# A change to a kernel

A Trainium2 kernel in Tile. Each change is traced through the code before it is run; then its result is given, and at the end why.

## The inputs

From the reference program:

~~~python
kernel_name = 'mk_recurrent_d2_jaxref_r8_d990b6'
~~~

The reference program's inputs, by name, type and shape:

~~~text
L0_attn_x: float32 [8, 1024, 128]
L0_attn_time_mix_k: float32 [1, 1, 128]
L0_attn_time_mix_v: float32 [1, 1, 128]
L0_attn_time_mix_r: float32 [1, 1, 128]
L0_attn_time_decay: float32 [16, 8]
L0_attn_time_first: float32 [16, 8]
L0_attn_Wk: float32 [128, 128]
L0_attn_Wv: float32 [128, 128]
L0_attn_Wr: float32 [128, 128]
L0_attn_Wo: float32 [128, 128]
L0_attn_ln_g: float32 [128]
L0_attn_ln_b: float32 [128]
L0_ffn_w_gate: float32 [352, 128]
L0_ffn_w_up: float32 [352, 128]
L0_ffn_w_down: float32 [128, 352]
L1_attn_Wq: float32 [1024, 128]
L1_attn_Wk: float32 [1024, 128]
L1_attn_Wv: float32 [1024, 128]
L1_attn_wq_conv: float32 [1024, 1, 4]
L1_attn_wk_conv: float32 [1024, 1, 4]
L1_attn_wv_conv: float32 [1024, 1, 4]
L1_attn_Wfa: float32 [128, 128]
L1_attn_Wfb: float32 [1024, 128]
L1_attn_Wb: float32 [8, 128]
L1_attn_Wga: float32 [128, 128]
L1_attn_Wgb: float32 [1024, 128]
L1_attn_A_log: float32 [8]
L1_attn_dt_bias: float32 [8, 128]
L1_attn_o_norm_w: float32 [128]
L1_attn_Wo: float32 [128, 1024]
L1_ffn_W1: float32 [4, 128, 512]
L1_ffn_b1: float32 [4, 512]
L1_ffn_W2: float32 [4, 512, 128]
L1_ffn_b2: float32 [4, 128]
L1_ffn_Wg: float32 [128, 4]
L1_ffn_bg: float32 [4]
~~~

## The kernel

This version passes the check below. Parts that the changes do not touch are left out, as marked.

~~~python
from contextlib import ExitStack
import concourse.bass as bass
import concourse.tile as tile
from concourse import mybir
from concourse._compat import with_exitstack
F32 = mybir.dt.float32
I32 = mybir.dt.int32
AF = mybir.ActivationFunctionType
ALU = mybir.AluOpType
AX = mybir.AxisListType
PSUM = bass.MemoryType.PSUM
DRAM = bass.MemoryType.DRAM
P = 128
NBP = 4
NC4 = 4
H = 8
LN_EPS = 1e-5
FI = 352
FCH = ((0, 128), (128, 128), (256, 96))
class K:
    def __init__(self, tc):
        self.tc = tc
        self.nc = tc.nc
    def t(self, pool, shape, tag, dt=F32):
        return pool.tile(shape, dt, name=tag, tag=tag)
def make_ident(nc, ident):
    nc.gpsimd.memset(ident, 0.0)
    nc.gpsimd.affine_select(out=ident, in_=ident, pattern=[[-1, P]], compare_op=ALU.not_equal,
                            fill=1.0, base=0, channel_multiplier=1)
def rsqrt(k, pool, v, n, tag):
    nc = k.nc
    y = k.t(pool, [P, n], tag + "_y")
    t = k.t(pool, [P, n], tag + "_nt")
    nc.vector.tensor_scalar(out=y.bitcast(I32), in0=v.bitcast(I32), scalar1=1, scalar2=None, op0=ALU.logical_shift_right)
    nc.vector.tensor_scalar(out=y.bitcast(I32), in0=y.bitcast(I32), scalar1=-1, scalar2=0x5F3759DF, op0=ALU.mult, op1=ALU.add)
    for _ in range(3):
        nc.gpsimd.tensor_tensor(out=t, in0=y, in1=y, op=ALU.mult)
        nc.gpsimd.tensor_tensor(out=t, in0=t, in1=v, op=ALU.mult)
        nc.gpsimd.tensor_scalar(out=t, in0=t, scalar1=-0.5, scalar2=1.5, op0=ALU.mult, op1=ALU.add)
        nc.gpsimd.tensor_tensor(out=y, in0=y, in1=t, op=ALU.mult)
    return y
# ... lines 42 to 60 left out
def load_weights(k, I, cst, c0, tmp, ps):
# ... lines 62 to 64 left out
    ld = nc.sync.dma_start
    def w(name, shape, src=None, eng=None, pool=None):
        a = k.t(pool or cst, shape, name)
        (eng or nc.sync).dma_start(out=a, in_=src if src is not None else I[name])
        return a
# ... lines 70 to 78 left out
    dexp = k.t(c0, [P, 1], "dexp")
    nc.scalar.activation(out=dexp, in_=td, func=AF.Exp)
    nc.vector.tensor_copy(k.decay, dexp.to_broadcast([P, 256]))
    k.tf = w("tf", [P, 1], pool=c0)
    lngb = w("lngb", [P, 2], pool=c0)
    wo = w("wo0T", [P, P], pool=c0)
# ... lines 85 to 90 left out
    k.bo0 = k.t(c0, [P, P], "bo0")
    nc.scalar.copy(k.bo0, pb[:, :P])
    nc.vector.tensor_scalar(out=wo, in0=wo, scalar1=lngb[:, 0:1], scalar2=None, op0=ALU.mult)
    pm = k.t(ps, [P, 512], "g")
    nc.tensor.matmul(pm[:, :P], lhsT=ones, rhs=wo, start=True, stop=True)
    k.wo0 = k.t(c0, [P, P], "wo0")
    nc.vector.tensor_tensor(out=k.wo0, in0=wo, in1=pm[:, :P], op=ALU.subtract)
    k.wgq = k.t(c0, [P, 2, FI], "wgq")
    for i, nm in enumerate(("wgate", "wup")):
        for o, n in FCH:
            r = k.t(tmp, [P, P], "wraw")[:n]
# ... lines 102 to 104 left out
            nc.tensor.transpose(pt[:, :n], r, k.ident[:n, :n])
            nc.scalar.copy(k.wgq[:, i, o:o + n], pt[:, :n])
    r = k.t(tmp, [P, FI], "wdraw")
    nc.sync.dma_start(out=r, in_=I["wdown"])
    quant(k, tmp, r, r, FI // 16, "wq22")
    k.wdq = k.t(c0, [P, 3, P], "wdq")
    for i, (o, n) in enumerate(FCH):
        pt = k.t(ps, [P, 512], "g")
        nc.tensor.transpose(pt[:n, :P], r[:, o:o + n], k.ident)
        nc.scalar.copy(k.wdq[:n, i, :], pt[:n, :P])
    k.cw = w("conv", [P, 2, H, 4])
    k.wfa = w("wfaT", [P, P])
    k.wfb = w("wfbT", [P, 1024])
    k.wb = w("wbT", [P, H])
    k.wga = w("wgaT", [P, P])
    al = w("alog", [P, H], I["alog"].to_broadcast([P, H]))
    k.negA = k.t(cst, [P, H], "negA")
    nc.scalar.activation(out=k.negA, in_=al, func=AF.Exp)
    nc.vector.tensor_scalar(out=k.negA, in0=k.negA, scalar1=-1.0, scalar2=None, op0=ALU.mult)
    k.dt = w("dt", [P, H])
    k.onw = w("onw", [P, 1])
# ... lines 126 to 129 left out
def value_weights(k, I, D, pool):
    nc = k.nc
    for i in range(4):
        wv = k.t(pool, [P, 256], "wv0")
        nc.sync.dma_start(out=wv, in_=I["wqkvT"][:, 2, 256 * i:256 * i + 256])
        cv = k.t(pool, [P, 4, 256], "cv0")
        nc.sync.dma_start(out=cv, in_=I["convv"][:, :, 256 * i:256 * i + 256].to_broadcast([P, 4, 256]))
        nc.vector.tensor_tensor(out=cv, in0=cv, in1=wv.unsqueeze(1).to_broadcast([P, 4, 256]), op=ALU.mult)
        nc.sync.dma_start(out=D["wv"][i], in_=cv)
def layer0(k, I, D, ctx):
    tc, nc = k.tc, k.nc
    wk = ctx.enter_context(tc.tile_pool(name="p1", bufs=2))
    st1 = ctx.enter_context(tc.tile_pool(name="p1s", bufs=2))
    ps = ctx.enter_context(tc.tile_pool(name="ps1", bufs=8, space=PSUM))
# ... lines 144 to 147 left out
    G = lambda: k.t(ps, [P, 512], "g")
    for bp in range(NBP):
        prev = None
        for c in range(NC4):
            g = bp * 4 + c
# ... lines 153 to 158 left out
            if c == 0:
                nc.vector.memset(xnT[:, :, 0:1], 0.0)
            else:
                nc.vector.tensor_copy(xnT[:, :, 0:1], prev["xnT"][:, :, 256:257])
            pt = G()
            for j in range(4):
                nc.tensor.transpose(pt[:, P * j:P * j + P], xn[:, j, :], k.ident)
            nc.scalar.copy(xnT[:, :, 1:257], pt.rearrange("p (b t) -> p b t", b=2))
            pr = []
            for i in range(3):
                q = G()
                q3 = q.rearrange("p (b t) -> p b t", b=2)
                nc.tensor.matmul(q3, lhsT=k.w0a[:, i, :], rhs=xnT[:, :, 1:257], start=True, stop=False)
                nc.tensor.matmul(q3, lhsT=k.w0b[:, i, :], rhs=xnT[:, :, 0:256], start=False, stop=True)
                pr.append(q)
            kk = k.t(wk, [P, 512], "k0")
            nc.scalar.copy(kk, pr[0])
            kv = k.t(wk, [P, 512], "kv0")
            nc.vector.tensor_tensor(out=kv, in0=pr[1], in1=kk, op=ALU.mult)
            sc = k.t(wk, [P, 2, 256], "scan")
            for b in range(2):
                nc.vector.tensor_tensor_scan(
                    out=sc[:, b, :], data0=k.decay, data1=kv[:, 256 * b:256 * b + 256],
                    initial=0.0 if c == 0 else prev["scan"][:, b, 255:256], op0=ALU.mult, op1=ALU.add)
            o = k.t(wk, [P, 512], "o0")
            nc.vector.scalar_tensor_tensor(out=kv, in0=kv, scalar=k.tf[:, 0:1], in1=sc.rearrange("p b t -> p (b t)"),
                                           op0=ALU.mult, op1=ALU.add)
            nc.vector.tensor_tensor(out=o, in0=kv, in1=pr[2], op=ALU.mult)
            prev = {"xnT": xnT, "scan": sc}
            po = G()
# ... lines 189 to 191 left out
            vo = k.t(st1, [P, 4], "vo")
            nc.vector.tensor_scalar(out=vo, in0=mv[:, :, 1], scalar1=LN_EPS, scalar2=None, op0=ALU.add)
            rs = rsqrt(k, st1, vo, 4, "rso")
            pw = G()
# ... lines 196 to 205 left out
            xqT = k.t(wk, [P, 512], "xqT")
            nc.scalar.copy(xqT, px)
            h = k.t(wk, [P, 4, FI], "h0")
            for j in range(4):
                pg, pu = G(), G()
                nc.tensor.matmul(pg[:, :FI], lhsT=xqT[:, P * j:P * j + P], rhs=k.wgq[:, 0, :], start=True, stop=True)
                nc.tensor.matmul(pu[:, :FI], lhsT=xqT[:, P * j:P * j + P], rhs=k.wgq[:, 1, :], start=True, stop=True)
                nc.scalar.activation(out=h[:, j, :], in_=pg[:, :FI], func=AF.Silu)
                nc.vector.tensor_tensor(out=h[:, j, :], in0=h[:, j, :], in1=pu[:, :FI], op=ALU.mult)
            hv = h.rearrange("p j f -> p (j f)")
            quant(k, wk, hv, hv, 4 * FI // 16, "qh")
            hT = k.t(wk, [P, 4, 3, P], "hT")
            for j in range(4):
                ph = G()
                for i, (f, n) in enumerate(FCH):
                    nc.tensor.transpose(ph[:n, P * i:P * i + P], h[:, j, f:f + n], k.ident)
                nc.scalar.copy(hT[:, j, 0:2, :], ph[:, 0:256].rearrange("p (i t) -> p i t", i=2))
                nc.scalar.copy(hT[:96, j, 2, :], ph[:96, 256:384])
            pd = G()
            for j in range(4):
                for i, (f, n) in enumerate(FCH):
                    nc.tensor.matmul(pd[:, P * j:P * j + P], lhsT=hT[:n, j, i, :], rhs=k.wdq[:n, i, :],
                                     start=(i == 0), stop=(i == 2))
            gg = k.t(wk, [P, 512], "g0")
            nc.scalar.activation(out=gg, in_=pd, func=AF.Silu)
            sv = s.rearrange("p j c -> p (j c)")
            nc.vector.tensor_mul(gg, gg, sv)
            x2 = k.t(wk, [P, 4, P], "x2")
            nc.vector.tensor_tensor(out=x2.rearrange("p j c -> p (j c)"), in0=gg,
                                    in1=xg.rearrange("p j c -> p (j c)"), op=ALU.add)
            nc.sync.dma_start(out=D["x2"][g], in_=x2)
            xn2 = layernorm(k, st1, wk, x2, "ln2")
            pt = G()
            for j in range(4):
                nc.tensor.transpose(pt[:, P * j:P * j + P], xn2[:, j, :], k.ident)
            xp = k.t(wk, [P, 2, 256], "xp1")
            nc.scalar.copy(xp.rearrange("p b t -> p (b t)"), pt)
            nc.sync.dma_start(out=D["xTp"][:, 2 * bp:2 * bp + 2, 3 + 256 * c:3 + 256 * c + 256], in_=xp)
def stats(k, pool, srcs, tag):
    nc = k.nc
    n = len(srcs)
    st = k.t(pool, [P, n, 6], tag + "_st")
    mv = k.t(pool, [P, n, 2], tag + "_mv")
    for j, s in enumerate(srcs):
        nc.vector.bn_stats(out=st[:, j, :], in_=s)
        nc.vector.bn_aggr(out=mv[:, j, :], in_=st[:, j, :])
    return mv
def layernorm(k, pool, wk, x, tag):
    nc = k.nc
    mv = stats(k, pool, [x[:, j, :] for j in range(4)], tag)
    v = k.t(pool, [P, 4], tag + "_v")
    nc.vector.tensor_scalar(out=v, in0=mv[:, :, 1], scalar1=LN_EPS, scalar2=None, op0=ALU.add)
    rs = rsqrt(k, pool, v, 4, tag)
    xn = k.t(wk, [P, 4, P], tag + "_xn")
    for j in range(4):
        nc.vector.tensor_scalar(out=xn[:, j, :], in0=x[:, j, :], scalar1=mv[:, j, 0:1], scalar2=rs[:, j:j + 1],
                                op0=ALU.subtract, op1=ALU.mult)
    return xn
def view(a, off, dims):
    return bass.AP(tensor=a.tensor, offset=a.offset + off, ap=[a.ap[0], *dims])
class Attn:
    def __init__(self, k, I, D, out, ctx):
        self.k, self.I, self.D, self.out = k, I, D, out
        tc, nc = k.tc, k.nc
        E = ctx.enter_context
        pool = lambda name, bufs, **kw: E(tc.tile_pool(name=name, bufs=bufs, **kw))
        self.sb = pool("sb", 1)
        self.pj = pool("pj", 1, space=PSUM)
        self.lv = pool("lv", 2, space=PSUM)
        self.gp = pool("gp", 4, space=PSUM)
        self.dr = pool("dr2", 2, space=DRAM)
        self.S = [self.t([P, H, P], "S%d" % b) for b in range(2)]
        self.vf = [self.t([P, 8, P], "vf%d" % i) for i in range(2)]
        self.af = [self.t([P, 8, P], "af%d" % i) for i in range(2)]
        self.vt = self.t([P, 8, 64], "vt")
        self.vb = self.t([P, 1024], "vb")
        self.U = self.t([P, 1024], "U")
        for a in self.vf + self.af + [self.vt, self.vb, self.U]:
            nc.gpsimd.memset(a, 0.0)
        nc.gpsimd.memset(self.vb[:, 0:1024:33], 1.0)
        self.nv = 0
        self.last = None
    def t(self, shape, tag, bufs=1):
        return self.sb.tile(shape, F32, name=tag, tag=tag, bufs=bufs)
    def G(self):
        return self.k.t(self.gp, [P, 512], "g")
    def tab(self, inst):
        if self.last is not None:
            self.k.tc.add_manual_dep(inst.ins, self.last.name,
                                     mybir.DependencyInfo(mybir.DependencyClass.NoSync, mybir.DependencyReason.DATA),
                                     reason="table order")
        self.last = inst.ins
    def run(self, batches):
        nx = self.prep(batches[0])
        for i in range(4):
            self.keys(nx, i)
            self.decays(nx, i)
            self.levels(nx, i)
        self.solve(nx)
        for n, g in enumerate(batches):
            cur, nx = nx, None
            if n + 1 < len(batches):
                nx = self.prep(batches[n + 1])
            for i in range(4):
                self.merge(cur, i)
                self.values(cur, i)
                if nx:
                    self.keys(nx, i)
                self.state(cur, i)
                if nx:
                    self.decays(nx, i)
                    self.levels(nx, i)
                self.output(cur, i)
            if nx:
                self.solve(nx)
            self.experts(cur)
    def prep(self, g):
        k, nc = self.k, self.k.nc
        bp, c = g // 4, g % 4
        B = {"g": g}
        xp = B["xp"] = self.t([P, 2, 260], "xp", 2)
        nc.sync.dma_start(out=xp, in_=self.D["xTp"][:, 2 * bp:2 * bp + 2, 256 * c:256 * c + 260])
        fa = B["fa"] = self.t([P, 512], "fa")
        pf = self.G()
        nc.tensor.matmul(pf.rearrange("p (b t) -> p b t", b=2), lhsT=k.wfa, rhs=xp[:, :, 4:260], start=True, stop=True)
        nc.scalar.copy(fa, pf)
        pb = self.G()
        for j in range(4):
            nc.tensor.matmul(pb[:, 8 * j:8 * j + 8], lhsT=self.tok(xp, j), rhs=k.wb, start=True, stop=True)
        be = B["beta"] = self.t([P, 4, H], "beta", 2)
        bv = be.rearrange("p j h -> p (j h)")
        self.tab(nc.scalar.activation(out=bv, in_=pb[:, :32], func=AF.Sigmoid))
        B["ssk"] = self.t([P, H, 4], "ssk", 2)
        B["ssq"] = self.t([P, H, 4], "ssq", 2)
        dt = lambda shape, tag: self.k.t(self.dr, shape, tag)
        B["dM"] = dt([4, 8, 4, 32, 162], "dM")
        B["dB"] = dt([4, P, 8, 96], "dB")
        B["dK"] = dt([4, P, 8, P], "dK")
        B["pairs"] = [{} for _ in range(4)]
        return B
    @staticmethod
    def tok(xp, j, shift=0):
        o = 3 - shift + P * (j % 2)
        return xp[:, j // 2, o:o + P]
    def keys(self, B, i):
        k, nc = self.k, self.k.nc
        V = nc.vector
        r = B["pairs"][i]
        F = r["F"] = self.t([P, 2, 2, 512], "F", 5)
        M = r["M"] = self.t([P, 8, 162], "M")
        w2 = self.t([P, 2, 256], "wqk", 2)
        nc.sync.dma_start(out=w2, in_=self.I["wqkvT"][:, 0:2, 256 * i:256 * i + 256])
        for hl in range(2):
            h = 2 * i + hl
            for n in range(2):
                q = 1 - n
                pp = k.t(self.pj, [P, 2, 512], "pj")
                for b in range(2):
                    nc.tensor.matmul(pp[:, b, :259], lhsT=w2[:, q, P * hl:P * hl + P], rhs=B["xp"][:, b, 0:259], start=True, stop=True)
                yt = self.t([P, 512], "y", 3)
                y = yt.rearrange("p (b t) -> p b t", b=2)
                w = k.cw[:, q, h, :]
                nc.scalar.activation(out=y, in_=pp[:, :, 3:259], func=AF.Copy, scale=w[:, 3:4])
                for j in range(3):
                    V.scalar_tensor_tensor(out=y, in0=pp[:, :, j:j + 256], scalar=w[:, j:j + 1], in1=y, op0=ALU.mult, op1=ALU.add)
                self.tab(nc.scalar.activation(out=F[:, n, hl, :], in_=yt, func=AF.Silu))
        for hl in range(2):
            h = 2 * i + hl
            pk, pq = self.G(), self.G()
            for j in range(4):
                cs = slice(P * j, P * j + P)
                nc.tensor.transpose(pk[:, cs], F[:, 0, hl, cs], k.ident)
                nc.tensor.transpose(pq[:, cs], F[:, 1, hl, cs], k.ident)
            kn = self.t([P, 512], "kn")
            nc.scalar.copy(kn, pk)
            jk = self.t([P, P], "junk")
            jd = self.t([P, P], "junkd")
            for j in range(4):
                cs = slice(P * j, P * j + P)
                nc.scalar.activation(out=jk, in_=pk[:, cs], func=AF.Square, accum_out=B["ssk"][:, h, j:j + 1])
                nc.scalar.activation(out=jk, in_=pq[:, cs], func=AF.Square, accum_out=B["ssq"][:, h, j:j + 1])
                V.scalar_tensor_tensor(out=jd, in0=pq[:, cs], scalar=1.0, in1=kn[:, cs], op0=ALU.mult,
                                       op1=ALU.mult, accum_out=M[:, 4 * hl + j, 161:162])
        v = self.t([P, 8], "kv_v", 2)
        V.tensor_scalar(out=v, in0=B["ssk"][:, 2 * i:2 * i + 2, :].rearrange("p h j -> p (h j)"), scalar1=128e-6,
                        scalar2=None, op0=ALU.add)
        rv = self.t([P, 8], "kv_r", 2)
        V.reciprocal(rv, v)
        V.tensor_tensor(out=M[:, :, 80].rearrange("p (h j) -> p h j", h=2), in0=rv.rearrange("p (h j) -> p h j", h=2),
                        in1=B["beta"][:, :, 2 * i:2 * i + 2].rearrange("p j h -> p h j"), op=ALU.mult)
        y = rsqrt(k, self.sb, v, 8, "kv")
        ik = r["ik"] = self.t([P, 8], "ik", 5)
        nc.gpsimd.tensor_tensor(out=ik, in0=y, in1=v, op=ALU.mult)
    def decays(self, B, i):
        k, nc = self.k, self.k.nc
        V = nc.vector
        r = B["pairs"][i]
        a = r["a"] = self.t([P, 1024], "a", 2)
        RR = self.t([P, 1024], "R")
        EE = r["KB"] = self.t([P, 1024], "KB", 2)
        first = True
        for hl in range(2):
            h = 2 * i + hl
            cs = slice(512 * hl, 512 * hl + 512)
            pz = self.G()
            nc.tensor.matmul(pz, lhsT=k.wfb[:, P * h:P * h + P], rhs=B["fa"], start=True, stop=True)
            dt = k.dt[:, h:h + 1]
            nc.scalar.activation(out=EE[:, cs], in_=pz, func=AF.Abs, bias=dt)
            nc.scalar.activation(out=RR[:, cs], in_=pz, func=AF.Relu, bias=dt)
        self.tab(nc.scalar.activation(out=EE, in_=EE, func=AF.Exp, scale=-1.0))
        self.tab(nc.scalar.activation(out=a, in_=EE, func=AF.Ln, bias=1.0))
        V.tensor_add(RR, RR, a)
        V.tensor_scalar(out=a, in0=EE, scalar1=1.0, scalar2=-1.0, op0=ALU.add, op1=ALU.add)
        V.tensor_sub(EE, EE, a)
        V.tensor_add(RR, RR, EE)
        for hl in range(2):
            h = 2 * i + hl
            cs = slice(512 * hl, 512 * hl + 512)
            self.tab(nc.scalar.activation(out=a[:, cs], in_=RR[:, cs], func=AF.Exp, scale=k.negA[:, h:h + 1]))
    def levels(self, B, i):
        k, nc = self.k, self.k.nc
        V = nc.vector
        r = B["pairs"][i]
        F, M, tot = r["F"], r["M"], r["a"]
        KB = r["KB"]
        A = self.t([P, 8, 96], "A")
        V.tensor_tensor(out=KB, in0=F[:, 0].rearrange("p h t -> p (h t)"), in1=tot, op=ALU.mult)
        Fm = F.rearrange("p i h t -> p i (h t)")
        for l in range(7):
            hh = 1 << l
            if l % 2 == 0:
                la = k.t(self.lv, [P, 512], "lv")
            for u in range(8):
                o = la[:, 256 * (l % 2) + 32 * u:256 * (l % 2) + 32 * u + 32]
# ... lines 440 to 445 left out
                else:
                    if l == 6:
                        o = la[:, 64 * u:64 * u + 64]
                    for b in range(0, P, 2 * hh):
                        L = slice(P * u + b, P * u + b + hh)
                        R = slice(P * u + b + hh, P * u + b + 2 * hh)
# ... lines 452 to 460 left out
            V.tensor_tensor(out=Kl, in0=Kl, in1=tr.unsqueeze(2).to_broadcast([P, nb, hh]), op=ALU.mult)
            nt = self.t([P, nb], "tot%d" % l, 5 if l == 6 else 1)
            V.tensor_tensor(out=nt, in0=tl, in1=tr, op=ALU.mult)
            tot = nt
            if l % 2 == 1:
                lv = la.rearrange("p (l u i e) -> p i l u e", l=2, u=8, i=2)
                for q in range(2):
                    o = 81 * q + 16 * (l - 1)
                    if l < 5:
                        nc.scalar.copy(M[:, :, o:o + 32].rearrange("p u (l e) -> p l u e", l=2), lv[:, q])
                    else:
                        nc.scalar.copy(M[:, :, o:o + 16], lv[:, q, 0])
            if l == 5:
                nc.scalar.copy(A[:, :, 0:32], la[:, 256:512].rearrange("p (u e) -> p u e", u=8))
            if l == 6:
                nc.scalar.copy(A[:, :, 32:96], la.rearrange("p (u e) -> p u e", u=8))
        r["gam"] = tot
        for qd in range(4):
            nc.sync.dma_start(out=B["dM"][i, :, qd].rearrange("u s e -> s u e"), in_=M[32 * qd:32 * qd + 32])
        nc.sync.dma_start(out=B["dB"][i], in_=A)
        kb = self.t([P, 8, P], "kbw")
        for hl in range(2):
            pk = self.G()
            for j in range(4):
                nc.tensor.transpose(pk[:, P * j:P * j + P], KB[:, 512 * hl + P * j:512 * hl + P * j + P], k.ident)
            nc.scalar.copy(kb[:, 4 * hl:4 * hl + 4, :], pk.rearrange("p (u d) -> p u d", u=4))
        nc.sync.dma_start(out=B["dK"][i], in_=kb)
    def solve(self, B):
        k, nc = self.k, self.k.nc
        V = nc.vector
        dM = B["dM"].rearrange("i u q s e -> (i u q) s e")
        U, vb = self.U, self.vb
        w = self.t([P, 32], "w")
        wn = self.t([P, 32], "wn")
        U3, vb3 = U.rearrange("p (a b) -> p a b", a=32), vb.rearrange("p (a b) -> p a b", a=32)
        for q in (1, 0):
            for half in range(2):
                pk = self.t([P, 16 * 81], "pk")
                nc.sync.dma_start(out=pk.rearrange("p (s e) -> p s e", s=16), in_=dM[:, 16 * half:16 * half + 16, 81 * q:81 * q + 81])
                o = 16 * half
                if q == 0:
                    nc.scalar.copy(w[:, o:o + 16], pk[:, 80:16 * 81:81])
                    nc.scalar.mul(wn[:, o:o + 16], w[:, o:o + 16], -1.0)
                else:
                    nc.scalar.copy(U[:, 33 * o:33 * o + 16 * 33 - 32:33], pk[:, 80:16 * 81:81])
                for l in range(5):
                    hh = 1 << l
                    nb = max(8 // hh, 1)
                    if l == 4 and half == 1:
                        continue
                    src = view(pk, 16 * l + (8 if half and l < 4 else 0), [[2 * hh * 81 + hh, nb], [81, hh], [1, hh]])
                    dst = view(U, 33 * o + hh, [[2 * hh * 32 + 2 * hh, nb], [32, hh], [1, hh]])
                    if q == 0:
                        V.tensor_tensor(out=dst, in0=src, in1=view(wn, o, [[2 * hh, nb], [1, hh], [0, hh]]), op=ALU.mult)
                    else:
                        nc.scalar.copy(dst, src)
            if q == 1:
                B["dA"] = k.t(self.dr, [4, 8, 4, 32, 32], "dA")
# ... lines 519 to 525 left out
        Z = self.t([P, 256], "Z")
# ... lines 527 to 548 left out
        V.tensor_tensor(out=U3, in0=vb3, in1=w.unsqueeze(1).to_broadcast([P, 32, 32]), op=ALU.mult)
        vt = self.t([P, 1024], "tmp")
        nc.scalar.copy(vt.rearrange("p (b a) -> p a b", a=32), U3)
        for nm, src in (("dV", U), ("dT", vt)):
            B[nm] = k.t(self.dr, [4, 8, 4, 32, 32], nm)
            nc.sync.dma_start(out=B[nm].rearrange("i u q s t -> (i u q) (s t)"), in_=src)
    def merge(self, B, i):
        k, nc = self.k, self.k.nc
        r = B["pairs"][i]
        vf, af, vt = self.vf[self.nv % 2], self.af[self.nv % 2], self.vt
        self.nv += 1
        r["vf"], r["af"] = vf, af
        kb = r["kb"] = self.t([P, 8, P], "kb", 2)
        nc.sync.dma_start(out=kb, in_=B["dK"][i])
        AK = self.t([P, 8, 96], "AK")
        nc.sync.dma_start(out=AK, in_=B["dB"][i])
        nc.sync.dma_start(out=af[0:64, :, 64:128], in_=B["dB"][i, 0:64, :, 32:96])
        for b in (0, 64):
            nc.sync.dma_start(out=af[b:b + 32, :, b + 32:b + 64], in_=B["dB"][i, b:b + 32, :, 0:32])
        for qd in range(4):
            rows = slice(32 * qd, 32 * qd + 32)
            nc.sync.dma_start(out=vf[rows, :, rows], in_=B["dV"][i, :, qd].rearrange("u s t -> s u t"))
            nc.sync.dma_start(out=af[rows, :, rows], in_=B["dA"][i, :, qd].rearrange("u s t -> s u t"))
            if qd < 3:
                cs = slice(32, 64) if qd == 1 else slice(0, 32)
                nc.sync.dma_start(out=vt[rows, :, cs], in_=B["dT"][i, :, qd].rearrange("u s t -> s u t"))
        fs = self.t([P, 8, 32], "fs")
        pf = self.G()
        for b in (0, 64):
            L, R = slice(b, b + 32), slice(b + 32, b + 64)
            for u in range(8):
                nc.tensor.matmul(pf[L, 32 * u:32 * u + 32], lhsT=AK[R, u, 0:32], rhs=vf[R, u, R], start=True, stop=True,
                                 tile_position=(b + 32, b))
            nc.scalar.mul(fs[L], pf[L, 0:256].rearrange("p (u t) -> p u t", u=8), -1.0)
        for b in (0, 64):
            L, R = slice(b, b + 32), slice(b + 32, b + 64)
            for u in range(8):
                nc.tensor.matmul(pf[L, 256 + 32 * u:288 + 32 * u], lhsT=vt[L, u, 0:32], rhs=fs[L, u, :], start=True, stop=True,
                                 tile_position=(b, b))
            nc.scalar.copy(vf[L, :, R], pf[L, 256:512].rearrange("p (u t) -> p u t", u=8))
        pt = self.G()
        L, R = slice(0, 32), slice(32, 64)
        for u in range(8):
            nc.tensor.matmul(pt[R, 32 * u:32 * u + 32], lhsT=fs[L, u, :], rhs=vt[L, u, 0:32], start=True, stop=True,
                             tile_position=(0, 32))
        nc.scalar.copy(vt[R, :, 0:32], pt[R, 0:256].rearrange("p (u t) -> p u t", u=8))
        L, R = slice(0, 64), slice(64, 128)
        f2 = self.t([P, 8, 64], "f2")
        pf = self.G()
        for u in range(8):
            nc.tensor.matmul(pf[L, 64 * u:64 * u + 64], lhsT=AK[R, u, 32:96], rhs=vf[R, u, R], start=True, stop=True,
                             tile_position=(64, 0))
        nc.scalar.mul(f2[L], pf[L].rearrange("p (u t) -> p u t", u=8), -1.0)
        pf = self.G()
        for u in range(8):
            nc.tensor.matmul(pf[L, 64 * u:64 * u + 64], lhsT=vt[L, u, :], rhs=f2[L, u, :], start=True, stop=True,
                             tile_position=(0, 0))
        nc.scalar.copy(vf[L, :, R], pf[L].rearrange("p (u t) -> p u t", u=8))
    def values(self, B, i):
        k, nc = self.k, self.k.nc
        wv = self.t([P, 4, 256], "wv")
        nc.sync.dma_start(out=wv, in_=self.D["wv"][i])
        vN = B["pairs"][i]["vN"] = self.t([P, 2, 2, 2, P], "vN", 2)
        for c in range(2):
            pv = self.G()
            for b in range(2):
                for j in range(4):
                    nc.tensor.matmul(pv[:, 256 * b:256 * b + 256], lhsT=self.tok(B["xp"], 2 * b + c, 3 - j), rhs=wv[:, j, :],
                                     start=(j == 0), stop=(j == 3))
            self.tab(nc.scalar.activation(out=vN[:, c].rearrange("p b h d -> p (b h d)"), in_=pv, func=AF.Silu))
    def state(self, B, i):
        k, nc = self.k, self.k.nc
        V = nc.vector
        r = B["pairs"][i]
        F, kb, vN, vf, af = r["F"], r["kb"], r["vN"], r["vf"], r["af"]
        if i == 0 and B["g"] % 4 == 0:
            for s in self.S:
                nc.gpsimd.memset(s, 0.0)
        so = r["so"] = self.t([P, 2, 2, 2], "so", 2)
        jk = self.t([P, P], "junk")
        Q = [(b, hl, slice(P * (2 * b + hl), P * (2 * b + hl) + P)) for b in range(2) for hl in range(2)]
        for c in range(2):
            cols = lambda q, hl, b: F[:, q, hl, P * (2 * b + c):P * (2 * b + c) + P]
            pr = self.G()
            for b, hl, cs in Q:
                nc.tensor.matmul(pr[:, cs], lhsT=cols(0, hl, b), rhs=self.S[b][:, 2 * i + hl, :], start=True, stop=True)
            rr = self.t([P, 512], "rr", 2)
            for b, hl, cs in Q:
                u = 4 * hl + 2 * b + c
                V.scalar_tensor_tensor(out=rr[:, cs], in0=vN[:, c, b, hl, :], scalar=r["ik"][:, u:u + 1], in1=pr[:, cs],
                                       op0=ALU.mult, op1=ALU.subtract)
            pu = self.G()
            for b, hl, cs in Q:
                nc.tensor.matmul(pu[:, cs], lhsT=vf[:, 4 * hl + 2 * b + c, :], rhs=rr[:, cs], start=True, stop=True)
            u = self.t([P, 512], "u", 2)
            nc.scalar.copy(u, pu)
            pq = self.G()
            for b, hl, cs in Q:
                nc.tensor.matmul(pq[:, cs], lhsT=cols(1, hl, b), rhs=self.S[b][:, 2 * i + hl, :], start=True, stop=False)
                nc.tensor.matmul(pq[:, cs], lhsT=af[:, 4 * hl + 2 * b + c, :], rhs=u[:, cs], start=False, stop=True)
            pS = self.G()
            for b, hl, cs in Q:
                nc.tensor.matmul(pS[:, cs], lhsT=kb[:, 4 * hl + 2 * b + c, :], rhs=u[:, cs], start=True, stop=True)
            for b, hl, cs in Q:
                S = self.S[b][:, 2 * i + hl, :]
                n = 4 * hl + 2 * b + c
                V.scalar_tensor_tensor(out=S, in0=S, scalar=r["gam"][:, n:n + 1], in1=pS[:, cs], op0=ALU.mult, op1=ALU.add)
            nc.scalar.copy(vN[:, c].rearrange("p b h d -> p (b h d)"), pq)
            for b, hl, cs in Q:
                nc.scalar.activation(out=jk, in_=vN[:, c, b, hl, :], func=AF.Square, accum_out=so[:, hl, b, c:c + 1])
    def output(self, B, i):
        k, nc = self.k, self.k.nc
        V = nc.vector
        r = B["pairs"][i]
        o, so = r["vN"], r["so"]
        if i == 0:
            ga = B["ga"] = self.t([P, 512], "ga")
            pg = self.G()
            nc.tensor.matmul(pg.rearrange("p (b t) -> p b t", b=2), lhsT=k.wga, rhs=B["xp"][:, :, 3:259], start=True, stop=True)
            nc.scalar.copy(ga, pg)
            B["s1"] = self.t([P, 512], "s1")
        wgb = self.t([P, 256], "wgb")
        nc.sync.dma_start(out=wgb, in_=self.I["wgbT"][:, 256 * i:256 * i + 256])
        wo = self.t([P, 2, P], "wo")
        nc.sync.dma_start(out=wo, in_=self.I["wo1T"][:, 2 * i:2 * i + 2, :])
        nc.gpsimd.tensor_scalar(out=wo, in0=wo, scalar1=k.onw[:, 0:1], scalar2=None, op0=ALU.mult)
        v = self.t([P, 8], "ov", 2)
        nc.gpsimd.tensor_scalar(out=v, in0=B["ssq"][:, 2 * i:2 * i + 2, :].rearrange("p h j -> p (h j)"), scalar1=128e-5 * P,
                                scalar2=16384e-11 * P, op0=ALU.mult, op1=ALU.add)
        nc.gpsimd.tensor_tensor(out=v, in0=v, in1=so.rearrange("p h b c -> p (h b c)"), op=ALU.add)
        nc.gpsimd.tensor_scalar(out=v, in0=v, scalar1=1.0 / P, scalar2=None, op0=ALU.mult)
        y = rsqrt(k, self.sb, v, 8, "oy")
        pw = self.G()
        for c in range(2):
            pg = self.G()
            for b in range(2):
                nc.tensor.matmul(pg[:, 256 * b:256 * b + 256], lhsT=B["ga"][:, P * (2 * b + c):P * (2 * b + c) + P], rhs=wgb,
                                 start=True, stop=True)
            sg = self.t([P, 512], "sg", 2)
            self.tab(nc.scalar.activation(out=sg, in_=pg, func=AF.Sigmoid))
            pt = self.G()
            for b in range(2):
                for hl in range(2):
                    cs = slice(P * (2 * b + hl), P * (2 * b + hl) + P)
                    n = 4 * hl + 2 * b + c
                    V.scalar_tensor_tensor(out=sg[:, cs], in0=o[:, c, b, hl, :], scalar=y[:, n:n + 1], in1=sg[:, cs],
                                           op0=ALU.mult, op1=ALU.mult)
                    nc.tensor.transpose(pt[:, cs], sg[:, cs], k.ident)
            oT = self.t([P, 512], "oT")
            nc.scalar.copy(oT, pt)
            for b in range(2):
                j = 2 * b + c
                for hl in range(2):
                    nc.tensor.matmul(pw[:, P * j:P * j + P], lhsT=oT[:, P * (2 * b + hl):P * (2 * b + hl) + P], rhs=wo[:, hl, :],
                                     start=(hl == 0), stop=(hl == 1))
        if i == 0:
            nc.scalar.copy(B["s1"], pw)
        else:
            V.tensor_tensor(out=B["s1"], in0=B["s1"], in1=pw, op=ALU.add)
    def experts(self, B):
        k, nc = self.k, self.k.nc
        V = nc.vector
        xp = B["xp"]
        pl = self.G()
        for j in range(4):
            nc.tensor.matmul(pl[:, 4 * j:4 * j + 4], lhsT=self.tok(xp, j), rhs=k.wg, start=True, stop=True)
        lg = self.t([P, 4, 4], "lg")
        V.tensor_tensor(out=lg, in0=pl[:, 0:16].rearrange("p (j e) -> p j e", j=4),
                        in1=k.bg.unsqueeze(1).to_broadcast([P, 4, 4]), op=ALU.add)
        mx = self.t([P, 4], "mx")
        V.tensor_reduce(out=mx, in_=lg, axis=AX.X, op=ALU.max)
        oh = self.t([P, 4, 4], "oh")
        V.tensor_tensor(out=oh, in0=lg, in1=mx.unsqueeze(2).to_broadcast([P, 4, 4]), op=ALU.is_equal)
        free = self.t([P, 4], "free")
        V.tensor_scalar(out=free, in0=oh[:, :, 0], scalar1=-1.0, scalar2=1.0, op0=ALU.mult, op1=ALU.add)
        for e in range(1, 4):
            V.tensor_tensor(out=oh[:, :, e], in0=oh[:, :, e], in1=free, op=ALU.mult)
            if e < 3:
                V.tensor_tensor(out=free, in0=free, in1=oh[:, :, e], op=ALU.subtract)
        acc = self.t([P, 512], "acc")
        po, pb = self.G(), self.G()
        ohT = self.t([4, 512], "ohT")
        for j in range(4):
            nc.tensor.transpose(po[:4, P * j:P * j + P], oh[:, j, :], k.ident)
        nc.scalar.copy(ohT, po[:4, :])
        for j in range(4):
            nc.tensor.matmul(pb[:, P * j:P * j + P], lhsT=ohT[:, P * j:P * j + P], rhs=k.b2, start=True, stop=True)
        nc.scalar.copy(acc, pb)
        for e in range(4):
            w1 = self.t([P, 512], "w1")
            nc.sync.dma_start(out=w1, in_=self.I["w1"][e])
            w2 = self.t([P, 4, P], "w2")
            nc.sync.dma_start(out=w2, in_=self.I["w2"][e].rearrange("(b p) d -> p b d", p=P))
            for b in range(2):
                hT = []
                for f in range(4):
                    ph = self.G()
                    nc.tensor.matmul(ph[:, :256], lhsT=w1[:, P * f:P * f + P], rhs=xp[:, b, 3:259], start=True, stop=True)
                    hf = self.t([P, 256], "hf", 4)
                    self.tab(nc.scalar.activation(out=hf, in_=ph[:, :256], func=AF.Gelu, bias=k.b1[:, e, f:f + 1]))
                    hT.append(hf)
                py = self.G()
                for j in range(2):
                    for f in range(4):
                        nc.tensor.matmul(py[:, P * j:P * j + P], lhsT=hT[f][:, P * j:P * j + P], rhs=w2[:, f, :],
                                         start=(f == 0), stop=(f == 3))
                for j in range(2):
                    cs = slice(256 * b + P * j, 256 * b + P * j + P)
                    V.scalar_tensor_tensor(out=acc[:, cs], in0=py[:, P * j:P * j + P], scalar=oh[:, 2 * b + j, e:e + 1],
                                           in1=acc[:, cs], op0=ALU.mult, op1=ALU.add)
        self.tab(nc.scalar.activation(out=acc, in_=acc, func=AF.Silu))
        x2 = self.t([P, 512], "x2i")
        nc.sync.dma_start(out=x2, in_=self.D["x2"][B["g"]].rearrange("p j c -> p (j c)"))
        V.tensor_mul(acc, acc, B["s1"])
        V.tensor_add(acc, acc, x2)
        bp, c = B["g"] // 4, B["g"] % 4
        for b in range(2):
            nc.sync.dma_start(out=self.out[2 * bp + b, 256 * c:256 * c + 256, :].rearrange("(j t) c -> t j c", t=P),
                              in_=acc[:, 256 * b:256 * b + 256].rearrange("p (j c) -> p j c", j=2))
@with_exitstack
def tile_recurrent_d2(ctx, tc, I, out, debug=None):
    k = K(tc)
    E = ctx.enter_context
    cst = E(tc.tile_pool(name="cst", bufs=1))
    dr = E(tc.tile_pool(name="dr", bufs=1, space=DRAM))
    D = {"x2": k.t(dr, [16, P, 4, P], "dx2"), "wv": k.t(dr, [4, P, 4, 256], "dwv"), "xTp": k.t(dr, [P, 8, 1028], "dxTp")}
    with ExitStack() as c1:
        c0 = c1.enter_context(tc.tile_pool(name="c0", bufs=1))
        with tc.tile_pool(name="tmp", bufs=2) as tmp, tc.tile_pool(name="ps0", bufs=2, space=PSUM) as ps:
# ... lines 778 to 783 left out
_OUTS = [((8, 1024, 128), "float32")]
def lay(inputs):
# ... lines 786 to 800 left out
    d["wfaT"], d["wfbT"], d["wbT"] = c(g["L1_attn_Wfa"].T), c(g["L1_attn_Wfb"].T), c(g["L1_attn_Wb"].T)
    d["wgaT"], d["wgbT"] = c(g["L1_attn_Wga"].T), c(g["L1_attn_Wgb"].T)
    d["alog"] = g["L1_attn_A_log"].reshape(1, 8)
    d["dt"] = c(g["L1_attn_dt_bias"].T)
    d["onw"] = g["L1_attn_o_norm_w"].reshape(128, 1)
    d["wo1T"] = c(g["L1_attn_Wo"].reshape(128, 8, 128).transpose(2, 1, 0))
    d["w1"], d["w2"], d["b2"] = g["L1_ffn_W1"], g["L1_ffn_W2"], g["L1_ffn_b2"]
    d["b1"] = c(g["L1_ffn_b1"].reshape(4, 4, 128).transpose(2, 0, 1))
    d["wg"], d["bg"] = g["L1_ffn_Wg"], g["L1_ffn_bg"].reshape(1, 4)
    return d
def kernel(**inputs):
    import concourse.bacc as _bacc
    from concourse.bass_utils import run_bass_kernel_spmd as _run
    nc = _bacc.Bacc("TRN2", target_bir_lowering=False, num_devices=1)
    arrays, I = {}, {}
    for name, a in lay(inputs).items():
        arrays[f"in_{name}_dram"] = a
        I[name] = nc.dram_tensor(f"in_{name}_dram", a.shape, mybir.dt.from_np(a.dtype), kind="ExternalInput").ap()
    shape, dtype = _OUTS[0]
    out = nc.dram_tensor("out_0_dram", shape, F32, kind="ExternalOutput").ap()
    with tile.TileContext(nc) as tc:
        tile_recurrent_d2(tc, I, out)
    r = _run(nc, [arrays], core_ids=[0])
    return r.results[0]["out_0_dram"]
~~~

## The check

Each version is built for the chip and then run in the instruction-level simulator with its race detector on. The run must end, and the outputs must be finite and agree with the reference within bounds. A version can fail by a data race, a semaphore race, a deadlock, NaN or inf, wrong values, a read of memory that it has not written, or a refusal by the build. The simulator fills memory that was never written with NaN and refuses most reads of bytes that still belong to an earlier tile. Tile gives a tile its slot at its first write; tiles of one tag take their slots in the order in which the code first writes them, while other ready work may be reordered; a deadlock over slots is found when the kernel is built. The race detector takes semaphore waits and drains, with what follows from them, as order. Queue order serves between TensorE's matmuls and transposes, except in the row-tile case below; on another engine it does not order a compute instruction's write after an earlier compute instruction's read, whatever the distance. It also counts as data races, when nothing orders them, two engines on one PSUM bank and 32-partition quadrant, reads included; two matmuls from different row tiles of one tiling mode into one bank and quadrant; and two Pool instructions in which different Q7 cores both read or both write the same 16 partitions, the cores being counted from each operand's start partition. A wait on an engine's compute instruction covers its earlier compute instructions. Most reads of SBUF or PSUM bytes last written under another tensor's name are refused, padding included.

## Change 1, to the kernel above

~~~diff
--- before.py
+++ after.py
@@ -272,7 +272,8 @@
         self.sb = pool("sb", 1)
         self.pj = pool("pj", 1, space=PSUM)
         self.lv = pool("lv", 2, space=PSUM)
-        self.gp = pool("gp", 4, space=PSUM)
+        self.gp = pool("gp", 2, space=PSUM)
+        self.st = pool("st", 2, space=PSUM)
         self.dr = pool("dr2", 2, space=DRAM)
         self.S = [self.t([P, H, P], "S%d" % b) for b in range(2)]
         self.vf = [self.t([P, 8, P], "vf%d" % i) for i in range(2)]
@@ -289,6 +290,8 @@
         return self.sb.tile(shape, F32, name=tag, tag=tag, bufs=bufs)
     def G(self):
         return self.k.t(self.gp, [P, 512], "g")
+    def Q(self):
+        return self.k.t(self.st, [P, 512], "q")
     def tab(self, inst):
         if self.last is not None:
             self.k.tc.add_manual_dep(inst.ins, self.last.name,
@@ -296,29 +299,41 @@
                                      reason="table order")
         self.last = inst.ins
     def run(self, batches):
-        nx = self.prep(batches[0])
-        for i in range(4):
-            self.keys(nx, i)
-            self.decays(nx, i)
-            self.levels(nx, i)
-        self.solve(nx)
-        for n, g in enumerate(batches):
-            cur, nx = nx, None
-            if n + 1 < len(batches):
-                nx = self.prep(batches[n + 1])
-            for i in range(4):
-                self.merge(cur, i)
-                self.values(cur, i)
-                if nx:
-                    self.keys(nx, i)
+        todo = [(n, i) for n in range(len(batches)) for i in range(4)]
+        Bs = {}
+        def batch(n):
+            if n not in Bs:
+                Bs[n] = self.prep(batches[n])
+            return Bs[n]
+        self.decays(batch(0), 0)
+        self.keys(batch(0), 0)
+        for m, (n, i) in enumerate([(-1, i) for i in range(4)] + todo):
+            cur = Bs.get(n)
+            if cur:
+                self.gates(cur, i)
                 self.state(cur, i)
-                if nx:
-                    self.decays(nx, i)
-                    self.levels(nx, i)
+            nxt = todo[m] if m < len(todo) else None
+            if nxt:
+                self.levels(batch(nxt[0]), nxt[1])
+            nx2 = todo[m + 1] if m + 1 < len(todo) else None
+            if nx2:
+                self.decays(batch(nx2[0]), nx2[1])
+            if cur and i < 3:
+                self.values(cur, i + 1)
+            if nx2:
+                self.keys(batch(nx2[0]), nx2[1])
+            if cur:
+                if i < 3:
+                    self.merge(cur, i + 1)
                 self.output(cur, i)
-            if nx:
-                self.solve(nx)
-            self.experts(cur)
+            if i == 3:
+                if n + 1 in Bs:
+                    self.solve(Bs[n + 1])
+                if cur:
+                    self.experts(cur)
+                if n + 1 in Bs:
+                    self.merge(Bs[n + 1], 0)
+                    self.values(Bs[n + 1], 0)
     def prep(self, g):
         k, nc = self.k, self.k.nc
         bp, c = g // 4, g % 4
@@ -371,7 +386,8 @@
                 self.tab(nc.scalar.activation(out=F[:, n, hl, :], in_=yt, func=AF.Silu))
         for hl in range(2):
             h = 2 * i + hl
-            pk, pq = self.G(), self.G()
+            pp = k.t(self.pj, [P, 2, 512], "pj")
+            pk, pq = pp[:, 0, :], pp[:, 1, :]
             for j in range(4):
                 cs = slice(P * j, P * j + P)
                 nc.tensor.transpose(pk[:, cs], F[:, 0, hl, cs], k.ident)
@@ -480,7 +496,7 @@
         nc.sync.dma_start(out=B["dB"][i], in_=A)
         kb = self.t([P, 8, P], "kbw")
         for hl in range(2):
-            pk = self.G()
+            pk = k.t(self.lv, [P, 512], "lv")
             for j in range(4):
                 nc.tensor.transpose(pk[:, P * j:P * j + P], KB[:, 512 * hl + P * j:512 * hl + P * j + P], k.ident)
             nc.scalar.copy(kb[:, 4 * hl:4 * hl + 4, :], pk.rearrange("p (u d) -> p u d", u=4))
@@ -629,7 +645,7 @@
         Q = [(b, hl, slice(P * (2 * b + hl), P * (2 * b + hl) + P)) for b in range(2) for hl in range(2)]
         for c in range(2):
             cols = lambda q, hl, b: F[:, q, hl, P * (2 * b + c):P * (2 * b + c) + P]
-            pr = self.G()
+            pr = self.Q()
             for b, hl, cs in Q:
                 nc.tensor.matmul(pr[:, cs], lhsT=cols(0, hl, b), rhs=self.S[b][:, 2 * i + hl, :], start=True, stop=True)
             rr = self.t([P, 512], "rr", 2)
@@ -637,16 +653,16 @@
                 u = 4 * hl + 2 * b + c
                 V.scalar_tensor_tensor(out=rr[:, cs], in0=vN[:, c, b, hl, :], scalar=r["ik"][:, u:u + 1], in1=pr[:, cs],
                                        op0=ALU.mult, op1=ALU.subtract)
-            pu = self.G()
+            pu = self.Q()
             for b, hl, cs in Q:
                 nc.tensor.matmul(pu[:, cs], lhsT=vf[:, 4 * hl + 2 * b + c, :], rhs=rr[:, cs], start=True, stop=True)
             u = self.t([P, 512], "u", 2)
             nc.scalar.copy(u, pu)
-            pq = self.G()
+            pq = self.Q()
             for b, hl, cs in Q:
                 nc.tensor.matmul(pq[:, cs], lhsT=cols(1, hl, b), rhs=self.S[b][:, 2 * i + hl, :], start=True, stop=False)
                 nc.tensor.matmul(pq[:, cs], lhsT=af[:, 4 * hl + 2 * b + c, :], rhs=u[:, cs], start=False, stop=True)
-            pS = self.G()
+            pS = self.Q()
             for b, hl, cs in Q:
                 nc.tensor.matmul(pS[:, cs], lhsT=kb[:, 4 * hl + 2 * b + c, :], rhs=u[:, cs], start=True, stop=True)
             for b, hl, cs in Q:
@@ -656,19 +672,31 @@
             nc.scalar.copy(vN[:, c].rearrange("p b h d -> p (b h d)"), pq)
             for b, hl, cs in Q:
                 nc.scalar.activation(out=jk, in_=vN[:, c, b, hl, :], func=AF.Square, accum_out=so[:, hl, b, c:c + 1])
-    def output(self, B, i):
-        k, nc = self.k, self.k.nc
-        V = nc.vector
-        r = B["pairs"][i]
-        o, so = r["vN"], r["so"]
+    def gates(self, B, i):
+        k, nc = self.k, self.k.nc
         if i == 0:
             ga = B["ga"] = self.t([P, 512], "ga")
             pg = self.G()
             nc.tensor.matmul(pg.rearrange("p (b t) -> p b t", b=2), lhsT=k.wga, rhs=B["xp"][:, :, 3:259], start=True, stop=True)
             nc.scalar.copy(ga, pg)
-            B["s1"] = self.t([P, 512], "s1")
         wgb = self.t([P, 256], "wgb")
         nc.sync.dma_start(out=wgb, in_=self.I["wgbT"][:, 256 * i:256 * i + 256])
+        B["pairs"][i]["sg"] = []
+        for c in range(2):
+            pg = self.G()
+            for b in range(2):
+                nc.tensor.matmul(pg[:, 256 * b:256 * b + 256], lhsT=B["ga"][:, P * (2 * b + c):P * (2 * b + c) + P], rhs=wgb,
+                                 start=True, stop=True)
+            sg = self.t([P, 512], "sg", 2)
+            self.tab(nc.scalar.activation(out=sg, in_=pg, func=AF.Sigmoid))
+            B["pairs"][i]["sg"].append(sg)
+    def output(self, B, i):
+        k, nc = self.k, self.k.nc
+        V = nc.vector
+        r = B["pairs"][i]
+        o, so = r["vN"], r["so"]
+        if i == 0:
+            B["s1"] = self.t([P, 512], "s1")
         wo = self.t([P, 2, P], "wo")
         nc.sync.dma_start(out=wo, in_=self.I["wo1T"][:, 2 * i:2 * i + 2, :])
         nc.gpsimd.tensor_scalar(out=wo, in0=wo, scalar1=k.onw[:, 0:1], scalar2=None, op0=ALU.mult)
@@ -680,12 +708,7 @@
         y = rsqrt(k, self.sb, v, 8, "oy")
         pw = self.G()
         for c in range(2):
-            pg = self.G()
-            for b in range(2):
-                nc.tensor.matmul(pg[:, 256 * b:256 * b + 256], lhsT=B["ga"][:, P * (2 * b + c):P * (2 * b + c) + P], rhs=wgb,
-                                 start=True, stop=True)
-            sg = self.t([P, 512], "sg", 2)
-            self.tab(nc.scalar.activation(out=sg, in_=pg, func=AF.Sigmoid))
+            sg = r["sg"][c]
             pt = self.G()
             for b in range(2):
                 for hl in range(2):
@@ -747,7 +770,7 @@
                     hf = self.t([P, 256], "hf", 4)
                     self.tab(nc.scalar.activation(out=hf, in_=ph[:, :256], func=AF.Gelu, bias=k.b1[:, e, f:f + 1]))
                     hT.append(hf)
-                py = self.G()
+                py = self.Q()
                 for j in range(2):
                     for f in range(4):
                         nc.tensor.matmul(py[:, P * j:P * j + P], lhsT=hT[f][:, P * j:P * j + P], rhs=w2[:, f, :],
~~~

### Trace

1. Hunks in order.
 - Pools: `gp` goes from 4 to 2 PSUM buffers; new pool `st` has 2; method `Q()` uses tag "q".
 - `run`: a new loop over `todo` with a lazy `batch(n)`; order per trip is gates, state, levels, decays, values, keys, merge, output, then at i == 3 solve, experts, merge, values.
 - `keys`: `pk`, `pq` become the halves of one "pj" tile.
 - `levels`: the KB transposes use tag "lv".
 - `state`: pr, pu, pq, pS use tag "q".
 - `output` is split: `gates` makes ga, wgb and two "sg" tiles; `output` reads `r["sg"][c]`.
 - `experts`: `py` uses tag "q".

2. PSUM space. "pj" is [P, 2, 512] fp32, 4 KiB, 2 banks with 1 buffer. "lv" is 2 banks, "gp" 2, "st" 2. The sum is 8 banks, and the Trainium skill's PSUM page gives 8 banks of 2 KiB per partition. It fits. Each half of "pj" fills one bank, so `pk` and `pq` sit in separate banks.

3. Loop indices. Trip m has cur = todo[m-4] (none for m = 0..3), levels on todo[m], decays and keys on todo[m+1].
 - Before the loop: prep(0), decays and keys of (0,0).
 - m = 0: levels (0,0), decays and keys (0,1).
 - m = 3: levels (0,3); `batch(1)` runs prep(1); decays and keys (1,0); then solve(0), merge(0,0), values(0,0).
 - m = 4: cur is (0,0): gates, state, levels (1,0), decays (1,1), values (0,1), keys (1,1), merge (0,1), output (0,0).
 - m = 7: cur is (0,3): gates, state, levels (1,3), then `self.decays(batch(nx2[0]), nx2[1])` with todo[8] = (2,0), which runs prep(2); keys (2,0); output (0,3); solve(1); experts(0); merge(1,0); values(1,0).
 The look-ahead is five pairs. At m = 7 batches 0, 1 and 2 coexist.

4. Five-buffer tags. "F" of pair p is written at trip p-1 and last read by state at trip p+4. At trip m, state of pair m-4 precedes keys of pair m+1, so pairs m-3 to m+1 make 5 tiles, which is the buffer count. "ik" follows the same pattern. "tot6" is written by levels at trip m after state of m-4, so 4 others are live. These hold.

5. Two-buffer pair tags. "a" and "KB": levels m reads the pair written one trip earlier, before decays m+1 finishes its own; 2 suffice. "M" has 1 buffer: levels m sends it to dM before keys m+1 in code. "vN": values of p+1 writes while output p still reads p; two tiles. "kb" likewise. "sg": gates writes two and output of the same trip reads both, before the next gates. All close in code order.

6. Per-batch tags. Which have 2 buffers yet three live batches at m = 7? `xp = B["xp"] = self.t([P, 2, 260], "xp", 2)`, "beta", "ssk", "ssq".
 - "beta" and "ssk" of batch 0 are last read in keys (0,3), at trip 2, long past.
 - "ssq" of batch 0 is read by `output(0,3)`, after keys(2,0) in code. Its accumulate in keys(2,0) must wait for that read on Pool. The read needs `so` from state(0,3) and an "ov" slot, neither behind keys(2,0), so reordering can resolve this one.
 - "xp" of batch 0 is read by `experts(0)`: `lhsT=self.tok(xp, j)` into `pl`, and `rhs=xp[:, b, 3:259]` into `ph`. That call comes after prep(2) in the same trip.

7. Following "xp" at m = 7. prep(0) took one slot at its `dma_start(out=xp, ...)`, prep(1) the other at m = 3. xp(1) is still needed by values (1,0) and later ones, and by experts(1). The third first write, xp(2), needs the slot of xp(0), which is freed after all its accessors, the last being the `ph` matmuls of experts(0). Can experts(0) be run ahead of the waiting load?
 - prep(2) does `pf = self.G()` and writes it by a matmul with `rhs=xp[:, :, 4:260]`. So the first write of that "g" tile waits for xp(2).
 - experts(0) writes `pl`, `po`, `pb` and every `ph` through `self.G()`, the same tag "g" in the same pool, later in the code. Tiles of one tag are first written in code order, so none of these can be written before `pf` of prep(2).
 - The cycle: xp(2) load, waits for release of xp(0), waits for the experts(0) matmuls into "g", wait for `pf` of prep(2), waits for the xp(2) load.
 No reordering that keeps the tag order breaks it.

8. A second edge agrees. `tab` chains activations: the Sigmoid on `bv` in prep(2) comes before the Gelu of experts(0) in the chain. The Sigmoid reads `pb`, whose matmuls use `self.tok(xp, j)` of xp(2). The Gelu must drain `ph` tiles so that further `ph` matmuls, readers of xp(0), get "g" slots. This closes the same cycle independently.

9. Did the old order have this? There prep(n+1) came at the start of batch n, after experts(n-1) had been written, so only xp(n) and xp(n+1) were live. Two buffers matched. The diff moves prep two batches ahead of experts and leaves the count at 2.

10. Does trip m = 7 with a third batch occur? The call to `run` is in left-out lines of `tile_recurrent_d2`. The printed code has `D["x2"]` with 16 batches, `g // 4` and `g % 4`, and state resets S when `B["g"] % 4 == 0`, so a run covers at least the four chunks c of one sequence. Three batches suffice.

11. Remaining places, briefly. "g" with 2 buffers: output keeps `pw` and one `pt`; experts keeps `po` and `pb`, then `ph`, with `py` in "q". In `state`, pr is read by rr before pq needs its slot, and pu by the copy to u before pS does. "s1" of batch n is first written at output(n,0), after experts(n-1). "ga" has one buffer, last read in gates(n-1,3). `vf`, `af` alternate: merge of p+1 writes the pair that state p does not use. `decays` before `keys` needs only `fa`, written in prep. No further fault shows.

12. Weighing. PSUM space, the split sigmoid and the new "q" tag hold. The "xp" tag asks for a third live tile with 2 slots, and the wait runs through tag "g" and the table chain back to itself on every schedule. The forecast is a slot deadlock that the build would find at prep of the third batch.

Verdict before the run: it deadlocks (chance of passing: 4 in 100).

### Result

The version deadlocked.

~~~text
DeadlockException: Deadlock detected!
Tile xp_8727 (needed by I-8728, InstDMACopy from kernel.py::342) is waiting for a slot of tag 'xp' (without tag= or offset=, a tile's tag is its name) of pool 'sb' (bufs=2); all of that tag's slots are held by xp_4388, xp_6010.
Tile w1_9129 (needed by I-9130, InstDMACopy from kernel.py::762) is waiting for a slot of tag 'w1' (without tag= or offset=, a tile's tag is its name) of pool 'sb' (bufs=1); all of that tag's slots are held by w1_9071.
Tile w2_9131 (needed by I-9132, InstDMACopy from kernel.py::764) is waiting for a slot of tag 'w2' (without tag= or offset=, a tile's tag is its name) of pool 'sb' (bufs=1); all of that tag's slots are held by w2_9073.
Tile x2i_12345 (needed by I-12346, InstDMACopy from kernel.py::784) is waiting for a slot of tag 'x2i' (without tag= or offset=, a tile's tag is its name) of pool 'sb' (bufs=1); all of that tag's slots are held by x2i_9304.
Tile wv_9806 (needed by I-9807, InstDMACopy from kernel.py::626) is waiting for a slot of tag 'wv' (without tag= or offset=, a tile's tag is its name) of pool 'sb' (bufs=1); all of that tag's slots are held by wv_9397.
Tile AK_9944 (needed by I-9945, InstDMACopy from kernel.py::580) is waiting for a slot of tag 'AK' (without tag= or offset=, a tile's tag is its name) of pool 'sb' (bufs=1); all of that tag's slots are held by AK_9312.
Tile wo_10030 (needed by I-10031, InstDMACopy from kernel.py::701) is waiting for a slot of tag 'wo' (without tag= or offset=, a tile's tag is its name) of pool 'sb' (bufs=1); all of that tag's slots are held by wo_8877.
Tile wgb_10085 (needed by I-10086, InstDMACopy from kernel.py::683) is waiting for a slot of tag 'wgb' (without tag= or offset=, a tile's tag is its name) of pool 'sb' (bufs=1); all of that tag's slots are held by wgb_9424.
[cut]
~~~

## Trying a fix

Step 7 of the trace found this fault: tile xp_8727 is the third batch's `dma_start(out=xp, ...)` in `prep`, and tag 'xp' (bufs=2) is held by xp_4388 and xp_6010, batches 0 and 1. The printed tags sum to about 207.5 KiB per partition, so a third buffer is likely too large. `experts` can reload its copy instead.

~~~diff
--- before.py
+++ after.py
@@ -732,5 +732,7 @@
         k, nc = self.k, self.k.nc
         V = nc.vector
-        xp = B["xp"]
+        bp, c = B["g"] // 4, B["g"] % 4
+        xp = self.t([P, 2, 260], "wv")
+        nc.sync.dma_start(out=xp, in_=self.D["xTp"][:, 2 * bp:2 * bp + 2, 256 * c:256 * c + 260])
         pl = self.G()
         for j in range(4):
~~~

The last reader of xp(0) becomes values(0,3) at trip 6, ahead of prep(2) at trip 7, so two buffers suffice. The reload needs 2080 bytes in the existing 4096-byte "wv" slot, so no space is added. In code it lies between values(0,3) and values(1,0), and experts(0) needs nothing from the latter. A remaining risk is "ssq", whose reuse relies on reordering before output(0,3), and a fault in left-out lines. Chance of passing: 84 in 100.

The patched version passed the check.

The run confirms the slot cure: the third batch's load no longer waits for `experts` of the first, though the patched version was not run on a chip. The patch has a price: each batch loads "xp" once more, and `values` of the next batch must wait for that "wv" slot. The space total counts constants whose loads are left out, so it is a guess in part. The two-slot "ssq" held.

## Why change 1 failed

Deciding rule, from the check's statement of Tile: tiles of one tag are first written in code order, so no reordering could put the "g" tiles of `experts` ahead of `pf` in the later `prep`. The message names only the slots.

In the passing kernel the same two-slot line was safe because `prep(batches[n + 1])` followed `experts` of batch n-1. The patch moves the last read of the tile from `prep` earlier: with its own copy in `experts`, that tile is last read by `values` of its batch's fourth pair, one trip before the `prep` of the batch two later.

On a chip. The build stops while the instructions are being ordered, so no program exists and nothing reaches a chip.

The trace in hindsight. The forecast was right, and by the real cause. Step 7 decided it, with step 3's trip table placing prep(2) ahead of experts(0).

Step 4 is false in one count: for "tot6", "so 4 others are live". When levels m writes, state of pair m-4 is already past, so pairs m-3, m-2 and m-1 are live: 3 others, 4 tiles with the new one, against 5 slots. Step 5 is false in its "likewise" for "kb": `output` does not read that tile, and its last reader, `state` of pair p, comes before `merge` of pair p+1 in the code, so two slots are still enough. Step 6 is false in a detail: the Pool read of "ssq" in `output` writes `v` and needs an "ov" slot but not `so`, which only the next instruction reads. Its conclusion stands, and the patched version passed with two "ssq" slots.

Step 10 inferred a third batch without the left-out call to `run`; the third "xp" tile in the message settles that doubt. Step 8's second closure through the table chain agrees with the code, but the message does not name it. No second fault was claimed, and none showed in the patched version.

To carry over. When a loop is rewritten to prepare work further ahead, count how many batches are alive at the new prefetch point against each per-batch tag's buffers, and check whether the last reader of the oldest tile sits behind the new prefetch, be it in another tag's write order or in a chain of added dependencies.
